# Two graph layers over a dense 4096-node adjacency as one hand-synchronised five-engine kernel

A Trainium2 kernel in raw Bass, reviewed for correctness before it was run.

## The reference

~~~python
import numpy as np
import jax
import jax.numpy as jnp
def _softmax(x, axis=-1):
    return jax.nn.softmax(x, axis=axis)
def _gelu(x):
    return jax.nn.gelu(x, approximate=True)
def _silu(x):
    return jax.nn.silu(x)
def _sigmoid(x):
    return jax.nn.sigmoid(x)
def _layernorm(x, axis=-1, eps=1e-05):
    m = jnp.mean(x, axis=axis, keepdims=True)
    v = jnp.var(x, axis=axis, keepdims=True)
    return (x - m) / jnp.sqrt(v + eps)
def _scatter_add(tgt, idx, src, axis=0):
    return tgt.at[idx].add(src)
def _segment_sum(src, seg, n):
    return jax.ops.segment_sum(src, seg, n)
kernel_name = 'mk_adj_preln_d2_adj_r2_9c2e24'
def setup_inputs(seed: int=0):
    np.random.seed(seed)
    _w = jnp.asarray
    def _rec_inputs():
        import jax
        import jax.numpy as jnp
        _gk = jax.random.key(seed)
        x = -0.0005207 + 1.001 * jax.random.normal(jax.random.fold_in(_gk, 1), (4096, 128), jnp.float32)
        _w = (1.0 + jnp.arange(4096, dtype=jnp.float32)) ** (-0.5)
        _w = _w / _w.mean()
        _pij = jnp.clip(0.00390625 * _w[:, None] * _w[None, :], 0.0, 1.0)
        _a = jax.random.uniform(jax.random.fold_in(_gk, 2), (4096, 4096)) < _pij
        _a = jnp.logical_or(_a, jnp.eye(4096, dtype=bool))
        _af = _a.astype(jnp.float32)
        _af = _af * jax.random.uniform(jax.random.fold_in(_gk, 3), (4096, 4096), jnp.float32, 0.05, 1)
        adj = _af
        return (x, adj)
    x, adj = _rec_inputs()
    def _L0_gnn_setup():
        import jax, jax.numpy as jnp
        import numpy as np
        N = 4096
        D_IN = 128
        D_OUT = 128
        key = jax.random.key(seed)
        k1, k2, k3 = jax.random.split(key, 3)
        input = jax.random.normal(k1, (N, D_IN), dtype=jnp.float32)
        adjacencyMatrix = jax.random.uniform(k2, (N, N), dtype=jnp.float32)
        W = jax.random.normal(k3, (D_OUT, D_IN), dtype=jnp.float32) * (1.0 / np.sqrt(D_IN))
        return {'input': input, 'adjacencyMatrix': adjacencyMatrix, 'W': W}
    _L0_gnn_all = _L0_gnn_setup()
    _L0_gnn_in = {k: v for k, v in _L0_gnn_all.items() if k in ('W',)}
    del _L0_gnn_all
    def _L1_gnn_setup():
        import jax, jax.numpy as jnp
        import numpy as np
        N = 10000
        D = 128
        F = 128
        K = F // 8
        key = jax.random.key(seed)
        k1, k2, k3, k4, k5 = jax.random.split(key, 5)
        h = jax.random.normal(k1, (N, D), dtype=jnp.float32)
        adj = jax.random.uniform(k2, (N, N), dtype=jnp.float32)
        W1 = jax.random.normal(k3, (D, K), dtype=jnp.float32) * 0.05
        W2 = jax.random.normal(k4, (K, D, F), dtype=jnp.float32) * 0.05
        b = jax.random.normal(k5, (K, F), dtype=jnp.float32) * 0.05
        return {'h': h, 'adj': adj, 'W1': W1, 'W2': W2, 'b': b}
    _L1_gnn_all = _L1_gnn_setup()
    _L1_gnn_in = {k: v for k, v in _L1_gnn_all.items() if k in ('W1', 'W2', 'b')}
    del _L1_gnn_all
    return {'x': x, 'adj': adj, 'L0_gnn_W': _L0_gnn_in['W'], 'L1_gnn_W1': _L1_gnn_in['W1'], 'L1_gnn_W2': _L1_gnn_in['W2'], 'L1_gnn_b': _L1_gnn_in['b']}
def reference(x, adj, L0_gnn_W, L1_gnn_W1, L1_gnn_W2, L1_gnn_b):
    import jax
    import jax.numpy as jnp
    def _L0_gnn_ref(input, adjacencyMatrix, W):
        import jax, jax.numpy as jnp
        import numpy as np
        N = 4096
        D_IN = 128
        D_OUT = 128
        d_inv_sqrt = jnp.sum(adjacencyMatrix, axis=1) ** (-0.5)
        A_norm = adjacencyMatrix * d_inv_sqrt[:, None] * d_inv_sqrt[None, :]
        h = A_norm @ input
        return h @ W.T
    def _L1_gnn_ref(h, adj, W1, W2, b):
        import jax, jax.numpy as jnp
        import numpy as np
        N = 10000
        D = 128
        F = 128
        K = F // 8
        node = h @ W1
        hw = jnp.einsum('nc,kcf->nkf', h, W2)
        x = jnp.einsum('nk,nkf->nf', node, hw)
        x = adj @ x
        x = x + node @ b
        return jax.nn.relu(x)
    h = jnp.maximum(_layernorm(x, axis=-1), 0.0)
    x = x + _L0_gnn_ref(h, adj, L0_gnn_W)
    h = jnp.maximum(_layernorm(x, axis=-1), 0.0)
    x = x + _L1_gnn_ref(h, adj, L1_gnn_W1, L1_gnn_W2, L1_gnn_b)
    return x
_drawn_inputs = setup_inputs
def setup_inputs(seed=0):
    import zlib
    import numpy as np
    out = dict(_drawn_inputs(seed))
    spreads = {}
    factors = {}
    for name, (base, spread) in spreads.items():
        noise = np.random.default_rng([zlib.crc32(name.encode()), seed]).standard_normal(out[name].shape)
        drawn = base * np.exp(spread * noise) if base else spread * noise
        out[name] = jnp.asarray(drawn.astype(out[name].dtype))
    for name, factor in factors.items():
        out[name] = (out[name] * factor).astype(out[name].dtype)
    return out
~~~

## The kernel

A first version; none has passed the check yet.

The kernel fuses a normalised graph convolution and a node-mixing graph layer, each with a pre-LayerNorm and a residual, into one raw program with explicit semaphores. Row degrees are built while strips of the transposed adjacency stream through a four-slot ring: ScalarE sums the natural upper part of each row, and a ones-matmul over VectorE partial sums supplies the rest, so propagation needs only one pass over the transposed matrix. A pipelined middle phase prepares group g+1 while group g forms its mixing products. The last phase streams adjacency units through sixteen slots, applies the ReLU, transposes back and adds the residual, all in fp32.

~~~python
from contextlib import ExitStack
import concourse.bass as bass
from concourse import mybir
P = 128
ALU = mybir.AluOpType
ACT = mybir.ActivationFunctionType
F32 = mybir.dt.float32
class Steps:
    def __init__(self, sem, base=0):
        self.sem, self.base, self.n = sem, base, 0
    def inc(self, instruction):
        instruction.then_inc(self.sem, 1)
        self.n += 1
    def wait(self, eng):
        eng.wait_ge(self.sem, self.base + self.n)
def two_graph_layers(nc, x_in, adj, adj_t, w_t, w1, w2, b, out):
    N, F = x_in.shape
    K = w1.shape[1]
    T = N // P
    CH = 512
    NC = N // CH
    G = CH // P
    R = 4
    KQ = CH // F
    Q = K // KQ
    UJ = 4
    NU = T // UJ
    EPS = 1e-5
    assert F == P and NC == 8 and NU == 8 and T % R == 0
    with ExitStack() as ctx:
        def sb(name, shape):
            return ctx.enter_context(nc.sbuf_tensor(name, shape, F32))
        def sem(name):
            return ctx.enter_context(nc.semaphore(name))
        big = sb("big", [P, 2 * NU * UJ * CH])
        ring = [big[:, s * N:(s + 1) * N] for s in range(R)]
        nat = [big[:, (R + s) * N:(R + s + 1) * N] for s in range(2)]
        unit = [big[:, s * UJ * CH:(s + 1) * UJ * CH].rearrange("p (j i) -> p j i", j=UJ) for s in range(2 * NU)]
        xs = sb("xs", [P, N])
        part = sb("part", [P, N])
        mixed = part
        prop_t = sb("prop_t", [P, N])
        node_t = prop_t[0:K, :]
        part_blk = sb("part_blk", [P, 2, P])
        feat = sb("feat", [P, 2, F])
        w2s = sb("w2s", [P, K * F])
        w_ts = sb("w_ts", [P, F])
        w1s = sb("w1s", [P, K])
        bs = sb("bs", [K, F])
        ident = sb("ident", [P, P])
        ones = sb("ones", [P, 2])
        eps = sb("eps", [P, 1])
        zero = sb("zero", [P, 1])
        stats = sb("stats", [P, T, 6])
        tmp = sb("tmp", [P, 5, T])
        ln = sb("ln", [P, T, 2])
        natsum = sb("natsum", [P, T])
        rows = sb("rows", [P, T])
        root = sb("root", [P, T])
        inv = sb("inv", [P, T])
        dnew = sb("dnew", [P, 2])
        deg = sb("deg", [P, T])
        coef = sb("coef", [P, 2, 2])
        prop_g = sb("prop_g", [P, CH])
        ln2 = sb("ln2", [P, G, 2])
        h2 = sb("h2", [P, CH])
        h2t = sb("h2t", [P, 2, CH])
        node = sb("node", [P, 2, G * K])
        mix = sb("mix", [P, 2, F])
        act2 = sb("act2", [P, 2, CH])
        ps = [ctx.enter_context(nc.psum_tensor(f"ps{i}", [P, CH], F32)) for i in range(8)]
        tail, psrow = ps[7], ps[7][:, 0:1]
        ps_y, ps_t, ps_node, ps_node_t = ps[4], ps[5], ps[6], ps[7]
        s_x = sem("x_landed")
        s_w = sem("weights_landed")
        s_nat = [sem(f"nat_landed{i}") for i in range(2)]
        s_ring = [sem(f"strip_landed{i}") for i in range(R)]
        s_unit = [sem(f"unit_landed{i}") for i in range(2 * NU)]
        s_const = sem("constants_set")
        s_natsum = sem("natural_part_summed")
        s_part = sem("part_block_ready")
        s_strip_read = sem("strip_read_by_vector")
        s_tail = sem("tail_product_ready")
        s_tail_added = sem("tail_added")
        s_rowps = sem("rowsum_in_psum")
        s_rows = sem("rowsum_ready")
        s_root = sem("root_ready")
        s_coef = sem("coefficients_ready")
        s_feat = sem("features_ready")
        s_step = sem("step_multiplied")
        s_v = sem("vector_steps")
        s_var = sem("variance_ready")
        s_std = sem("std_ready")
        s_evac = sem("propagated_out_of_psum_by_scalar")
        s_evacv = sem("propagated_out_of_psum_by_vector")
        s_pg = sem("propagated_group_copied")
        s_y = sem("y_ready")
        s_x1 = sem("x1_ready")
        s_passed = sem("scalar_wait_passed")
        s_var2 = sem("variance2_ready")
        s_std2 = sem("std2_ready")
        s_ln2 = sem("ln2_ready")
        s_h2 = sem("h2_ready")
        s_tr = sem("h2_transposed")
        s_h2t = sem("h2t_copied")
        s_nodeps = sem("node_in_psum")
        s_node = sem("node_copied")
        s_node_t = sem("node_t_copied")
        s_prod = sem("mix_products_ready")
        s_prod_read = sem("mix_products_read")
        s_mixed = sem("mixed_ready")
        s_um = sem("unit_multiplied")
        s_relu = sem("chunk_activated")
        s_back = sem("chunk_transposed_back")
        s_res = sem("chunk_result_ready")
        s_out = sem("result_stored")
        block = ctx.enter_context(nc.Block())
        adj_u = adj_t.rearrange("(u j p) i -> u p j i", j=UJ, p=P)
        def tile(buf, t):
            return buf[:, t * P:(t + 1) * P]
        def at(buf, start, size):
            return buf[:, bass.ds(start, size)]
        @block.sync
        def _(sp):
            def load_rows(k):
                if k >= 2:
                    sp.wait_ge(s_natsum, k - 1)
                sp.dma_start(nat[k % 2][:, 0:N - k * P], adj[k * P:(k + 1) * P, k * P:N]).then_inc(s_nat[k % 2], 16)
            load_rows(0)
            sp.dma_start(xs[:, :].rearrange("p (t f) -> p t f", f=F),
                         x_in.rearrange("(t p) f -> p t f", p=P)).then_inc(s_x, 16)
            for k in range(T):
                if k >= R:
                    sp.wait_ge(s_step, k - R + 1)
                    sp.wait_ge(s_strip_read, k - R + 1)
                sp.dma_start(ring[k % R], adj_t[k * P:(k + 1) * P, :]).then_inc(s_ring[k % R], 16)
                if k + 1 < T:
                    load_rows(k + 1)
            def load_unit(c, u, slot):
                sp.dma_start(unit[slot], adj_u[u][:, :, bass.ds(c * CH, CH)]).then_inc(s_unit[slot], 16)
            sp.wait_ge(s_natsum, T)
            for u in range(NU):
                load_unit(1, u, NU + u)
            sp.wait_ge(s_step, T)
            for u in range(NU):
                load_unit(0, u, u)
            with sp.Fori(1, NC // 2) as it:
                for h in range(2):
                    for u in range(NU):
                        sp.wait_ge(s_um, it * (2 * NU) + (h * NU + u + 1 - 2 * NU))
                        load_unit(it * 2 + h, u, h * NU + u)
            sp.wait_ge(s_out, 16 * NC)
        @block.gpsimd
        def _(pool):
            nc.gpsimd.memset(eps[:, :], EPS).then_inc(s_const, 1)
            nc.gpsimd.memset(zero[:, :], 0.0).then_inc(s_const, 1)
            nc.gpsimd.memset(ones[:, :], 1.0).then_inc(s_const, 1)
            nc.gpsimd.memset(ident[:, :], 0.0).then_inc(s_const, 1)
            pool.wait_ge(s_const, 4)
            nc.gpsimd.affine_select(out=ident[:, :], in_=ident[:, :], compare_op=ALU.not_equal, fill=1.0, base=0,
                                    pattern=[[-1, P]], channel_multiplier=1).then_inc(s_const, 1)
        @block.scalar
        def _(act):
            act.dma_start(w_ts[:, :], w_t).then_inc(s_w, 16)
            act.dma_start(w1s[:, :], w1).then_inc(s_w, 16)
            act.dma_start(bs[:, :], b).then_inc(s_w, 16)
            act.dma_start(w2s[:, :].rearrange("c (k f) -> c k f", f=F), w2.rearrange("k c f -> c k f")).then_inc(s_w, 16)
            act.wait_ge(s_const, 5)
            def sum_rows(k):
                n = N - k * P
                act.wait_ge(s_nat[k % 2], 16 * (k // 2 + 1))
                nc.scalar.activation(nat[k % 2][:, 0:n], nat[k % 2][:, 0:n], ACT.Copy,
                                     accum_out=natsum[:, k:k + 1]).then_inc(s_natsum, 1)
            act.wait_ge(s_var, 1)
            nc.scalar.activation(tmp[:, 0, :], tmp[:, 4, :], ACT.Sqrt, bias=zero[:, 0:1]).then_inc(s_std, 1)
            sum_rows(0)
            for k in range(T):
                act.wait_ge(s_rows, k + 1)
                nc.scalar.activation(root[:, k:k + 1], rows[:, k:k + 1], ACT.Sqrt,
                                     bias=zero[:, 0:1]).then_inc(s_root, 1)
                act.wait_ge(s_coef, k + 1)
                if k >= 2:
                    act.wait_ge(s_step, k - 1)
                nc.scalar.activation(feat[:, k % 2, :], tile(xs, k), ACT.Relu, scale=coef[:, k % 2, 0:1],
                                     bias=coef[:, k % 2, 1:2]).then_inc(s_feat, 1)
                if k + 1 < T:
                    sum_rows(k + 1)
            act.wait_ge(s_step, T)
            for c in range(0, NC - 1, 2):
                nc.scalar.activation(prop_t[:, c * CH:(c + 1) * CH], ps[c][:, :], ACT.Copy).then_inc(s_evac, 1)
            act.wait_ge(s_evac, 4)
            act.wait_ge(s_evacv, 3)
            act.wait_ge(s_tail_added, T)
            def pass_wait(semaphore, value):
                act.wait_ge(semaphore, value)
                act.sem_inc(s_passed, 1)
            def prep(g, par, first):
                if not first:
                    pass_wait(s_y, g)
                nc.scalar.activation(prop_g[:, :], at(prop_t, g * CH, CH), ACT.Copy).then_inc(s_pg, 1)
                act.wait_ge(s_var2, g + 1)
                nc.scalar.activation(tmp[:, 0, 0:G], tmp[:, 4, 0:G], ACT.Sqrt, bias=zero[:, 0:1]).then_inc(s_std2, 1)
                if not first:
                    act.wait_ge(s_tr, g)
                pass_wait(s_ln2, g + 1)
                for t in range(G):
                    nc.scalar.activation(tile(h2, t), at(xs, g * CH + t * P, P), ACT.Relu, scale=ln2[:, t, 0:1],
                                         bias=ln2[:, t, 1:2]).then_inc(s_h2, 1)
                act.wait_ge(s_tr, g + 1)
                if not first:
                    act.wait_ge(s_prod, (g - 1) * (Q * G))
                nc.scalar.activation(h2t[:, par, :], ps_t[:, :], ACT.Copy).then_inc(s_h2t, 1)
                pass_wait(s_nodeps, g + 1)
                nc.scalar.activation(node_t[:, bass.ds(g * CH, CH)], ps_node_t[0:K, :], ACT.Copy).then_inc(s_node_t, 1)
            prep(0, 0, True)
            prep(1, 1, False)
            with act.Fori(1, NC // 2) as it:
                prep(it * 2, 0, False)
                prep(it * 2 + 1, 1, False)
            def finish(c, h):
                act.wait_ge(s_um, c * NU + NU)
                nc.scalar.activation(act2[:, h, :], ps[h][:, :], ACT.Relu).then_inc(s_relu, 1)
                act.wait_ge(s_res, c + 1)
                act.dma_start(out.rearrange("(t p) f -> p t f", p=P)[:, bass.ds(c * G, G), :],
                              at(xs, c * CH, CH).rearrange("p (t f) -> p t f", f=F)).then_inc(s_out, 16)
            with act.Fori(0, NC // 2) as it:
                finish(it * 2, 0)
                finish(it * 2 + 1, 1)
        @block.vector
        def _(dve):
            v = Steps(s_v)
            def then(instruction, step):
                step.inc(instruction)
                step.wait(dve)
            def variance(st, n, step):
                total, gap, sq, var = tmp[:, 1, 0:n], tmp[:, 2, 0:n], tmp[:, 3, 0:n], tmp[:, 4, 0:n]
                step.inc(nc.vector.tensor_tensor(total, st[:, 0:n, 1], st[:, 0:n, 4], ALU.add))
                step.inc(nc.vector.tensor_tensor(gap, st[:, 0:n, 1], st[:, 0:n, 4], ALU.subtract))
                then(nc.vector.tensor_tensor(sq, st[:, 0:n, 2], st[:, 0:n, 5], ALU.add), step)
                then(nc.vector.tensor_scalar(sq, sq, 1.0 / F, EPS, ALU.mult, ALU.add), step)
                then(nc.vector.tensor_tensor(gap, gap, gap, ALU.mult), step)
                return nc.vector.scalar_tensor_tensor(out=var, in0=gap, scalar=0.25, in1=sq, op0=ALU.mult, op1=ALU.add)
            def inverse_root(square, rt, dst, s, step):
                then(nc.vector.reciprocal(dst, rt), step)
                then(nc.vector.tensor_tensor(s, dst, dst, ALU.mult), step)
                then(nc.vector.tensor_tensor(s, s, square, ALU.mult), step)
                then(nc.vector.tensor_scalar(s, s, -0.5, 1.5, ALU.mult, ALU.add), step)
                then(nc.vector.tensor_tensor(dst, dst, s, ALU.mult), step)
            def ln_scales(n, dst, step):
                rstd = tmp[:, 0, 0:n]
                inverse_root(tmp[:, 4, 0:n], tmp[:, 0, 0:n], tmp[:, 2, 0:n], tmp[:, 3, 0:n], step)
                rstd = tmp[:, 2, 0:n]
                step.inc(nc.vector.tensor_copy(dst[:, 0:n, 0], rstd))
                return nc.vector.scalar_tensor_tensor(out=dst[:, 0:n, 1], in0=tmp[:, 1, 0:n], scalar=-0.5, in1=rstd,
                                                      op0=ALU.mult, op1=ALU.mult)
            dve.wait_ge(s_x, 16)
            for t in range(T):
                v.inc(nc.vector.bn_stats(stats[:, t, :], tile(xs, t)))
            v.wait(dve)
            variance(stats, T, v).then_inc(s_var, 1)
            dve.wait_ge(s_std, 1)
            then(ln_scales(T, ln, v), v)
            def degree(k):
                dve.wait_ge(s_natsum, k + 1)
                if k == 0:
                    nc.vector.tensor_copy(rows[:, 0:1], natsum[:, 0:1]).then_inc(s_rows, 1)
                else:
                    dve.wait_ge(s_rowps, k)
                    nc.vector.tensor_tensor(rows[:, k:k + 1], psrow, natsum[:, k:k + 1], ALU.add).then_inc(s_rows, 1)
                dve.wait_ge(s_root, k + 1)
                inverse_root(rows[:, k:k + 1], root[:, k:k + 1], deg[:, k:k + 1], dnew[:, 0:1], v)
                if k >= 2:
                    dve.wait_ge(s_feat, k - 1)
                nc.vector.tensor_scalar(coef[:, k % 2, :], ln[:, k, :], deg[:, k:k + 1], None,
                                        ALU.mult).then_inc(s_coef, 1)
            degree(0)
            tail_sum = prop_t[:, N - CH:N]
            for k in range(T):
                strip = ring[k % R]
                dve.wait_ge(s_ring[k % R], 16 * (k // R + 1))
                if k + 1 < T:
                    if k == 0:
                        ins = nc.vector.tensor_copy(part_blk[:, 1, :], tile(strip, 1))
                    else:
                        v.wait(dve)
                        if k >= 2:
                            dve.wait_ge(s_rowps, k - 1)
                        ins = nc.vector.tensor_tensor(part_blk[:, (k + 1) % 2, :], tile(part, k + 1),
                                                      tile(strip, k + 1), ALU.add)
                    ins.then_inc(s_part, 1)
                if k + 2 < T:
                    rest = slice((k + 2) * P, N)
                    if k == 0:
                        v.inc(nc.vector.tensor_copy(part[:, rest], strip[:, rest]))
                    else:
                        v.inc(nc.vector.tensor_tensor(part[:, rest], part[:, rest], strip[:, rest], ALU.add))
                dve.wait_ge(s_tail, k + 1)
                if k == 0:
                    nc.vector.tensor_copy(tail_sum, tail[:, :]).then_inc(s_tail_added, 1)
                else:
                    dve.wait_ge(s_tail_added, k)
                    nc.vector.tensor_tensor(tail_sum, tail_sum, tail[:, :], ALU.add).then_inc(s_tail_added, 1)
                v.wait(dve)
                dve.wait_ge(s_part, min(k + 1, T - 1))
                dve.sem_inc(s_strip_read, 1)
                if k + 1 < T:
                    degree(k + 1)
            dve.wait_ge(s_step, T)
            for c in range(1, NC - 1, 2):
                nc.vector.tensor_copy(prop_t[:, c * CH:(c + 1) * CH], ps[c][:, :]).then_inc(s_evacv, 1)
            def prep_x1(g, step):
                dve.wait_ge(s_y, g + 1)
                for t in range(G):
                    xt = at(xs, g * CH + t * P, P)
                    step.inc(nc.vector.scalar_tensor_tensor(out=xt, in0=tile(ps_y, t), scalar=at(deg, g * G + t, 1),
                                                            in1=xt, op0=ALU.mult, op1=ALU.add))
                step.wait(dve)
                dve.sem_inc(s_x1, 1)
                for t in range(G):
                    step.inc(nc.vector.bn_stats(stats[:, t, :], at(xs, g * CH + t * P, P)))
                step.wait(dve)
                variance(stats, G, step).then_inc(s_var2, 1)
                dve.wait_ge(s_std2, g + 1)
                then(ln_scales(G, ln2, step), step)
                dve.sem_inc(s_ln2, 1)
            def prep_node(g, par):
                dve.wait_ge(s_nodeps, g + 1)
                nc.vector.tensor_copy(node[:, par, :], ps_node[:, 0:G * K]).then_inc(s_node, 1)
            def combine(g, par, t, step):
                for q in range(Q):
                    dve.wait_ge(s_prod, g * (Q * G) + (t * Q + q + 1))
                    if q == 0:
                        dve.wait_ge(s_node, g + 1)
                    for kk in range(KQ):
                        k = q * KQ + kk
                        src = ps[q][:, kk * F:(kk + 1) * F]
                        nd = node[:, par, t * K + k:t * K + k + 1]
                        o = mix[:, t % 2, :]
                        if k == 0:
                            then(nc.vector.tensor_scalar(o, src, nd, None, ALU.mult), step)
                            continue
                        dst = at(mixed, g * CH + t * P, P) if k == K - 1 else o
                        ins = nc.vector.scalar_tensor_tensor(out=dst, in0=src, scalar=nd, in1=o, op0=ALU.mult,
                                                             op1=ALU.add)
                        if kk < KQ - 1:
                            then(ins, step)
                        else:
                            ins.then_inc(s_prod_read, 1)
                            dve.wait_ge(s_prod_read, g * (Q * G) + (t * Q + q + 1))
            def group(g, par, step, last=False):
                combine(g, par, 0, step)
                if not last:
                    prep_x1(g + 1, step)
                combine(g, par, 1, step)
                combine(g, par, 2, step)
                if not last:
                    prep_node(g + 1, 1 - par)
                combine(g, par, 3, step)
            prep_x1(0, v)
            prep_node(0, 0)
            base = v.n
            with dve.Fori(0, NC // 2 - 1) as it:
                per = 2 * (G * (K - Q) + PREP)
                step = Steps(s_v, it * per + base)
                group(it * 2, 0, step)
                group(it * 2 + 1, 1, step)
                assert step.n == per, (step.n, per)
            step = Steps(s_v, base + per * (NC // 2 - 1))
            group(NC - 2, 0, step)
            group(NC - 1, 1, step, last=True)
            def add_back(c, h):
                dve.wait_ge(s_back, c + 1)
                nc.vector.tensor_tensor(at(xs, c * CH, CH), ps[2 + h][:, :], at(xs, c * CH, CH),
                                        ALU.add).then_inc(s_res, 1)
            with dve.Fori(0, NC // 2) as it:
                add_back(it * 2, 0)
                add_back(it * 2 + 1, 1)
        @block.tensor
        def _(pe):
            pe.wait_ge(s_const, 5)
            def step1(k, j, first=False, last=False):
                f = feat[:, j % 2, :]
                strip = ring[j]
                pe.wait_ge(s_feat, k + 1)
                nc.tensor.matmul(tail[:, :], f, strip[:, N - CH:N], start=True, stop=True).then_inc(s_tail, 1)
                for c in range(NC - 1):
                    if c == 3 and not last:
                        pe.wait_ge(s_part, k + 1)
                        pe.wait_ge(s_tail_added, k + 1)
                        nc.tensor.matmul(psrow, part_blk[:, (j + 1) % 2, :], ones[:, 0:1], start=True,
                                         stop=True).then_inc(s_rowps, 1)
                    ins = nc.tensor.matmul(ps[c][:, :], f, strip[:, c * CH:(c + 1) * CH], start=first, stop=last)
                ins.then_inc(s_step, 1)
            for k in range(R):
                pe.wait_ge(s_ring[k], 16)
                step1(k, k, first=(k == 0))
            with pe.Fori(1, T // R - 1) as it:
                for j in range(R):
                    pe.wait_ge(s_ring[j], it * 16 + 16)
                    step1(it * R + j, j)
            for j in range(R):
                pe.wait_ge(s_ring[j], 16 * (T // R))
                step1(T - R + j, j, last=(j == R - 1))
            pe.wait_ge(s_w, 64)
            def y_product(g, first=False):
                if not first:
                    pe.wait_ge(s_x1, g)
                pe.wait_ge(s_pg, g + 1)
                for t in range(G):
                    ins = nc.tensor.matmul(tile(ps_y, t), tile(prop_g, t), w_ts[:, :], start=True, stop=True)
                ins.then_inc(s_y, 1)
            def transposes(g):
                pe.wait_ge(s_h2, (g + 1) * G)
                for t in range(G):
                    ins = nc.tensor.transpose(tile(ps_t, t), tile(h2, t), ident[:, :])
                ins.then_inc(s_tr, 1)
            def nodes(g, par, first=False):
                if not first:
                    pe.wait_ge(s_node_t, g)
                pe.wait_ge(s_h2t, g + 1)
                for t in range(G):
                    nc.tensor.matmul(ps_node[:, t * K:(t + 1) * K], tile(h2t[:, par, :], t), w1s[:, :],
                                     start=True, stop=True)
                nc.tensor.matmul(ps_node_t[0:K, :], w1s[:, :], h2t[:, par, :], start=True, stop=True)\
                    .then_inc(s_nodeps, 1)
            def mix_products(g, par, t, first=False):
                for q in range(Q):
                    if not (first and t == 0):
                        pe.wait_ge(s_prod_read, g * (Q * G) + ((t - 1) * Q + q + 1))
                    nc.tensor.matmul(ps[q][:, :], tile(h2t[:, par, :], t), w2s[:, q * CH:(q + 1) * CH],
                                     start=True, stop=True).then_inc(s_prod, 1)
            def group(g, par, first=False, last=False):
                if not last:
                    y_product(g + 1)
                mix_products(g, par, 0, first)
                mix_products(g, par, 1)
                if not last:
                    transposes(g + 1)
                mix_products(g, par, 2)
                if not last:
                    nodes(g + 1, 1 - par)
                mix_products(g, par, 3)
            y_product(0, first=True)
            transposes(0)
            nodes(0, 0, first=True)
            group(0, 0, first=True)
            group(1, 1)
            with pe.Fori(1, NC // 2 - 1) as it:
                group(it * 2, 0)
                group(it * 2 + 1, 1)
            group(NC - 2, 0)
            group(NC - 1, 1, last=True)
            pe.wait_ge(s_prod_read, T * Q)
            pe.wait_ge(s_node_t, NC)
            def back(c, h, bank_used=True):
                if bank_used:
                    pe.wait_ge(s_res, c - 1)
                pe.wait_ge(s_relu, c + 1)
                for t in range(G):
                    ins = nc.tensor.transpose(tile(ps[2 + h], t), tile(act2[:, h, :], t), ident[:, :])
                ins.then_inc(s_back, 1)
            def chunk(c, h, uses, first=False, bank_used=True):
                nc.tensor.matmul(ps[h][:, :], bs[:, :], node_t[:, bass.ds(c * CH, CH)], start=True, stop=False)
                for u in range(NU):
                    pe.wait_ge(s_unit[h * NU + u], uses)
                    for j in range(UJ):
                        ins = nc.tensor.matmul(ps[h][:, :], tile(mixed, u * UJ + j), unit[h * NU + u][:, j, :],
                                               start=False, stop=(u == NU - 1 and j == UJ - 1))
                    ins.then_inc(s_um, 1)
                    if u == 1 and not first:
                        back(c - 1, 1 - h, bank_used)
            chunk(0, 0, 16, first=True)
            chunk(1, 1, 16, bank_used=False)
            chunk(2, 0, 32, bank_used=False)
            chunk(3, 1, 32)
            with pe.Fori(2, NC // 2) as it:
                chunk(it * 2, 0, it * 16 + 16)
                chunk(it * 2 + 1, 1, it * 16 + 16)
            back(NC - 1, 1)
PREP = 4 + 4 + 5 + 5 + 2
def kernel(x, adj, L0_gnn_W, L1_gnn_W1, L1_gnn_W2, L1_gnn_b):
    import numpy as np
    import concourse.bacc as bacc
    from concourse.bass_utils import run_bass_kernel_spmd
    adj = np.asarray(adj)
    arrays = {
        "x": np.ascontiguousarray(x),
        "adj": np.ascontiguousarray(adj),
        "adj_t": np.ascontiguousarray(adj.T),
        "w_t": np.ascontiguousarray(np.asarray(L0_gnn_W).T),
        "w1": np.ascontiguousarray(L1_gnn_W1),
        "w2": np.ascontiguousarray(L1_gnn_W2),
        "b": np.ascontiguousarray(L1_gnn_b),
    }
    nc = bacc.Bacc("TRN2", target_bir_lowering=False, num_devices=1)
    args = [nc.dram_tensor(n, a.shape, mybir.dt.from_np(a.dtype), kind="ExternalInput").ap() for n, a in arrays.items()]
    out = nc.dram_tensor("out", arrays["x"].shape, F32, kind="ExternalOutput").ap()
    two_graph_layers(nc, *args, out)
    result = run_bass_kernel_spmd(nc, [arrays], core_ids=[0])
    return result.results[0]["out"]
~~~

## The check

The check is the build for the chip, then a run in the instruction-level simulator with its race detector on. The run must end, and the outputs must be finite and agree with the reference within bounds. The ways it can end:

A. it passes
B. a data race: two accesses to the same memory (SBUF, PSUM or DRAM) that nothing orders, a PSUM bank conflict among them
C. a semaphore race: a wait that different increments can meet, or an increment or clear that is not ordered with a wait and can change what the wait sees
D. deadlock or hang: instructions wait on each other for ever, whether the build finds the cycle, the simulator stops, or the run times out
E. NaN or inf turns up in an output or on the way
F. wrong values: finite, but they differ from the reference by more than the check allows
G. a read of memory that was never written or still holds another tile's data, or an access out of bounds
H. the build refuses the kernel: no space, an operand or instruction that the hardware rules do not allow, or a check of the builder such as low-precision accumulation
I. the chip stops the program with an error

## The review, before the run

Space. `big` takes 128 KiB per partition, `xs`, `part` and `prop_t` 48 KiB, `w2s` 8 KiB and the small tensors about 19.5 KiB. The total is about 208,400 bytes against roughly 212,992 usable. It fits, with about 4.5 KB spare. The eight PSUM tensors fill the eight banks exactly.

Strip ring. SP reloads slot k%4 after `s_step >= k-R+1` and `s_strip_read >= k-R+1`, so both readers are done. PE waits 16, then `it*16+16` for it = 1..6 (32 to 112), then 128, which matches eight loads per slot.

Natural rows. `load_rows(k)` waits `s_natsum >= k-1`, so only one load per slot is in flight.

Bank 7, shared by `tail` and `psrow`.
- The tail product of step k is read by VectorE, which raises `s_tail_added` to k+1.
- PE waits for that value before writing `psrow`.
- The next tail product waits `s_feat >= k+2`. That follows `s_coef`, which follows the `degree(k+1)` read of `psrow`. No overlap.

`part_blk`. The write at k waits `s_rowps >= k-1`, which is the reader from step k-2. Slot parity `(j+1)%2` agrees with `(k+1)%2`. `s_part` reaches 31, and the `min(k+1, T-1)` bound respects that.

Overlay of units on ring and nat. Slots 8..11 cover `nat` and wait `s_natsum >= T`. Slots 0..7 cover the ring and wait only `s_step >= T`. VectorE's last strip reads (k = 29, 30) precede the 31st `s_part`, which PE waits for in step 30. They are ordered transitively.

Step counts. `variance` gives 5 and `ln_scales` with its wrapper 7, so `prep_x1` gives 4+4+5+7 = 20 = PREP. `combine` gives 12 per tile. `per` = 2*(48+20) = 136, and the two peeled groups start at base + 408.

Middle phase.
- `ps_y` is rewritten after `s_x1`, and `prop_g` after `s_y`.
- `h2` is rewritten after `s_tr`. `h2t[par]` is rewritten after `s_prod >= 16(g-1)`, the products of g-2.
- `ps_t` is safe because `nodes(g)` waits `s_h2t` before `transposes(g+1)`.
- `ps_node` is safe because `combine` waits `s_node` before any `s_prod_read` that PE needs.
- `ln2` is rewritten after `s_y`, and PE has waited `s_h2` by then.
- `node_t` overwrites a chunk of `prop_t` already copied to `prop_g`; `s_nodeps` comes later in that chain.

Progress. In `group(g)`, `y_product(g+1)` needs only `prep(g)` finished and the copy made. VectorE runs `prep_x1(g+1)` before `combine(g,1)`, so `transposes(g+1)` and `nodes(g+1)` can proceed. No cycle found.

Last phase.
- Unit waits are 16, 16, 32, 32, then 48 and 64. Reloads wait `s_um >= 16*it+8*h+u-15`, the matching earlier use.
- `ps[h]` is reused after `back(c-2)` waited `s_relu`.
- `act2[h]` is rewritten after `s_um` of chunk c, which PE reaches after `back(c-2)`.
- `ps[2+h]` is reused after `s_res >= c-1`. Chunks 0 and 1 skip that wait, but `s_prod_read >= 128` covers those banks.

VectorE read-after-write. Dependent operations wait on `s_v`, `s_prod_read`, `s_tail_added` or `s_node`, or on ScalarE's `s_root`, `s_std` or `s_std2`, which follow the write. Only the last matmul of a batch signals, which is sound because the Trainium skill's TensorE page says matmuls complete in program order.

Numerics. Merging the even and odd `bn_stats` halves gives sq/F + 0.25*gap² + eps. The Newton step refines the table square root. Degree scale is positive, so folding it inside ReLU is valid. `start=True` per column slice in one bank clears bits, not data, as the skill's PSUM page states.

Least trust: register-held operands inside `Fori`, above all `scalar=at(deg, g * G + t, 1)` together with a dynamic in-place `xt`. The page of facts does not settle whether the builder takes a dynamic pointer scalar. The unread `s_passed` increments are harmless.

A 64%, B 8%, C 4%, D 5%, E 1%, F 4%, G 2%, H 11%, I 1%.

Forecast: A

## The result

The version passed the check.

## Why

The run passed, and no earlier try or run with a part removed is shown. Why each place holds is therefore read from the code.

**Units over ring and nat.** Units 0 to 7 lie on the four strips, and 8 to 11 on the two natural-row slots. Slots 8 to 15 load after `sp.wait_ge(s_natsum, T)`, when ScalarE has finished its last sum. Slots 0 to 7 load after `sp.wait_ge(s_step, T)`. VectorE still reads strips at k = 29 and 30, and at k = 31 neither `if` body runs. Its k = 30 read raises `s_part` to 31, and PE waits for 31 in step 30. Moving that first wait below the unit loads would let a DMA write over rows still being summed.

**Bank 7.** `psrow` is column 0 of `tail`. PE writes it only after `pe.wait_ge(s_tail_added, k + 1)`. The next tail product waits `s_feat` at k+2, which needs `degree(k + 1)` to have read `psrow`. Dropping the `s_tail_added` wait would race the row-sum product against VectorE's read of the tail.

**Handing over the PSUM banks.** ScalarE evacuates banks 0, 2, 4, 6 and VectorE 1, 3, 5. ScalarE waits `s_evac` 4, `s_evacv` 3 and `s_tail_added` T before its first `s_pg`. PE waits for `s_pg` before it writes bank 4, and reaches banks 0 to 3 only later. That one chain covers the first mixing products, which skip their own wait through `first and t == 0`. Without the `s_evacv` wait, banks 1 and 3 would lean on VectorE finishing those copies before its later work behind `s_ln2` and `s_x1`, which PE also needs before the first mixing product.

**Increments issued by the sequencer.** `dve.sem_inc(s_strip_read, 1)` is not attached to a read. It is safe because `v.wait(dve)` and `dve.wait_ge(s_part, min(k + 1, T - 1))` come first and cover every strip read. `s_x1` and `s_ln2` likewise follow a completed step count. Without those waits, the increment could run ahead of the work it stands for.

**Step counts.** A tile of `combine` adds K - Q = 12 and `prep_x1` adds 4 + 4 + 5 + 7 = 20 = PREP. Two groups make 2 * (48 + 20) = 136. `assert step.n == per` catches a wrong PREP while the kernel is built.

**Mixing phase.** Bank q is rewritten after `g * (Q * G) + ((t - 1) * Q + q + 1)` reads, which is its previous use even when t = 0. `h2t[par]` is rewritten after 16(g - 1) products, the end of group g - 2. The earlier wait on `s_ln2` at g + 1 gives the same order again, since VectorE raises that value after tile 0 of group g - 1 in `combine`, whose wait on `s_prod` is higher.

**Last phase.** Slot h*8+u is reloaded at `s_um` 16*it + 8*h + u - 15, the number of its previous use. Unit waits are 16, 16, 32, 32, 48, 48, 64, 64 over the eight chunks. `back(c)` waits `s_relu` before the bank is used again by chunk c + 2.

**Numbers.** Strips before tile k plus the natural columns from k*P cover each row once. Self-loops of at least 0.05 keep the degrees positive.

The evidence does not settle the margin to the bounds, which of the orderings the checker itself leaned on, or what the unread `s_passed` is for. Each slip named here is not run.

## On a chip

A pass in the simulator does not show how close ScalarE's Sqrt comes on silicon; the Trainium skill's page "ScalarE: Activation LUTs" gives it a loose generation budget and advises measuring. The kernel refines it with one Newton step in `inverse_root`, but its accuracy on a chip is not run. Nothing shown tells how long the kernel takes there.

## The review in hindsight

The forecast was right. What decided it was following the reuse of storage by number: strip reads ending at k = 30 with the 31st `s_part`, 136 steps for two groups, and the unit waits and reload thresholds over all chunks.

Its place of least trust was `scalar=at(deg, g * G + t, 1)` with a dynamic in-place `xt`. The pass shows that the build takes this form and that it gives acceptable values in the simulator.

There is a real gap in coverage. The review never traced the evacuation of banks 0 to 6 into the middle phase, although the first mixing products skip their wait. Reading `act.wait_ge(s_evac, 4)` and `act.wait_ge(s_evacv, 3)` ahead of `prep(0, 0, True)` closes it. "No cycle found" was argued for the middle phase only. The first phase, where SP waits on `s_natsum` between strip loads, needed the same trace. `load_rows(k + 1)` needs sum k - 1, which needs strips only up to k - 3, so it cannot block on a strip still to be issued. The review also did not say why the unattached `sem_inc` calls on VectorE are safe.

## What to carry to other kernels

When a buffer or bank passes from one phase to the next, list every engine that last touched it and find the chain of waits that carries each of them to the new writer, above all where a first trip skips its own wait. When an increment is issued by the sequencer, as `sem_inc` is, and not attached to a producing instruction, check that a wait on completed work or an explicit drain stands before it. For thresholds inside loops, number each use of a slot and compare the wait with the number of the previous use on the first, middle and peeled trips.
